# A change to a kernel

A Trainium2 kernel in raw Bass. Each change is traced through the code before it is run; then its result is given, and at the end why.

## The inputs

From the reference program:

~~~python
kernel_name = 'mk_xattn_ffn_d2_seqx_r4_28ab5e'
~~~

The reference program's inputs, by name, type and shape:

~~~text
x: float32 [4, 512, 256]
ctx_1024: float32 [4, 512, 256]
L0_xattn_Wq: float32 [256, 256]
L0_xattn_bq: float32 [256]
L0_xattn_Wk: float32 [256, 256]
L0_xattn_bk: float32 [256]
L0_xattn_Wv: float32 [256, 256]
L0_xattn_bv: float32 [256]
L0_xattn_Er: float32 [512, 16]
L0_ffn_ln1_w: float32 [256]
L0_ffn_ln1_b: float32 [256]
L0_ffn_ln2_w: float32 [256]
L0_ffn_ln2_b: float32 [256]
L0_ffn_Wqkv: float32 [256, 768]
L0_ffn_bqkv: float32 [768]
L0_ffn_Wo: float32 [256, 256]
L0_ffn_bo: float32 [256]
L0_ffn_gate_W: float32 [256, 8]
L0_ffn_fc1_w: float32 [8, 1024, 256]
L0_ffn_fc1_b: float32 [8, 1024]
L0_ffn_fc2_w: float32 [8, 256, 1024]
L0_ffn_fc2_b: float32 [8, 256]
L1_xattn_Wq: float32 [256, 16, 64]
L1_xattn_bq: float32 [16, 64]
L1_xattn_Wk: float32 [256, 16, 64]
L1_xattn_bk: float32 [16, 64]
L1_xattn_Wv: float32 [256, 16, 64]
L1_xattn_bv: float32 [16, 64]
L1_xattn_Wo: float32 [16, 64, 256]
L1_xattn_bo: float32 [256]
L1_ffn_router_w: float32 [16, 256]
L1_ffn_router_b: float32 [16]
L1_ffn_expert_w: float32 [16, 256, 256]
~~~

## The kernel

This version passes the check below. Parts that the changes do not touch are left out, as marked.

~~~python
from contextlib import ExitStack
import concourse.bass as bass
from concourse import mybir
ALU = mybir.AluOpType
ACT = mybir.ActivationFunctionType
AX = mybir.AxisListType
F32 = mybir.dt.float32
F32R = mybir.dt.float32r
BF16 = mybir.dt.bfloat16
I32 = mybir.dt.int32
P = 128
D = 256
DK = D // P
B, S = 4, 512
T = B * S
TB = T // P
RT = S // P
# ... lines 18 to 24 left out
HP = H1 // 2
# ... lines 26 to 55 left out
for _n in range(B + 3):
    T_USES += [("t", _n, _k) for _k in range(DK) if _n < B]
    T_USES += [("w", 2 * (_n - 1) + _i) for _i in range(2) if 0 <= _n - 1 < B]
    T_USES += [("i",)] * (_n == 1)
    T_USES += [("n", _n - 2, _k) for _k in range(DK) if 0 <= _n - 2 < B]
    T_USES += [("g", _n - 3)] * (_n >= 3)
T_USES += [("g", B - 1)] * (("g", B - 1) not in T_USES)
T_AT = {use: i for i, use in enumerate(T_USES)}
NTB = 4
MIX_FIRST = [0, 1, 2, 3, 4, 5, 6, 8, 9, 10, 11, 7, 12, 13, 14, 15]
def sums_order(order):
    sums = [(order[0], 0)]
    for before, tb in zip(order, order[1:]):
        sums += [(tb, 0), (before, 1)]
    return sums + [(order[-1], 1)]
SUMS0 = sums_order(MIX_FIRST)
def head_of(g, j):
    return g // 2 * 2 * HQ + 2 * j + g % 2
def columns_of(g):
    return slice(g // 2 * P, g // 2 * P + P), slice(DH0 * (g % 2), DH0 * (g % 2) + DH0)
NUA = RT * HQ // 2
A_USES = [("l", 0), ("l", 1), ("q", 0), ("k", 0), ("q", 1)] + [("v", _t) for _t in range(RT)] + [("l", 2), ("l", 3)]
for _n in range(NJ + 1):
    A_USES += [("k", (_n + 1) // 2)] * (_n % 2 == 1 and _n + 1 < NJ)
    A_USES += [("h", _n // 2 - 3)] * (_n in (8, 12, 16))
    A_USES += [("q", (_n + 4) // 2)] * (_n % 2 == 0 and _n + 4 < NJ)
    A_USES += [("h", (_n - 7) // 2)] * (_n in (7, 11, 15))
    A_USES += [("v", _n + RT)] * (_n < TB - RT)
    A_USES += [("l", _i) for _i in range(4, TB // 2)] * (_n == 0)
    A_USES += [("p", _n - 1), ("o", _n - 1)] * (_n >= 1)
A_AT = {use: i for i, use in enumerate(A_USES)}
A_W = {use: i for i, use in enumerate([_u for _u in A_USES if _u[0] != "p"])}
A_GROUPS, A_UPTO, A_BY = [], [], {"act": 0, "dve": 0}
for _t in range(NJ * NUA):
    _r, _pr = divmod(_t % NUA, 2)
    for _js in ([(0, 1)] if _r < 2 else [(0,), (1,)]):
        _who = "act" if (_r, _pr) == (3, 0) else "dve"
        A_BY[_who] += 1
        A_GROUPS.append((_t, _js, _who, A_BY[_who]))
    A_UPTO.append(len(A_GROUPS))
A_DONE = {}
for _t, _js, _who, _k in A_GROUPS:
    A_DONE.setdefault((_t // 2), {})[_who] = _k
NC1 = B * HP
NST = NC1 * RT
VG, NV1 = 4, 6
def _v_chunks(s):
    m, r = divmod(s, RT)
    if m == 0:
        return [r] if r else []
    if s < NST and r == 2 and m % VG in (2, 3) and m // VG + 1 < NC1 // VG:
        return [RT * (m // VG + 1) + m % VG - 2]
# ... lines 108 to 123 stand in the diff
COLS = {}
_at = 0
for _name, _n in [("bq0", 2), ("bk0", 2), ("ln1w", 2), ("ln1b", 2), ("ln2w", 2), ("ln2b", 2), ("bqkv", 6),
                  ("bq1", HP), ("bk1", HP)]:
    COLS[_name] = _at
    _at += _n
NCOLS = _at
def build(nc, A, out):
    with ExitStack() as ctx:
        sem = lambda name: ctx.enter_context(nc.semaphore(name))
        base = nc.sbuf_base + 31 & ~31
        at = [base]
        def region(nbytes):
            o = at[0]
            at[0] += nbytes + 31 & ~31
            assert at[0] <= nc.sbuf_usable_end, at[0]
            return o
        def place(name, shape, dt, o=None):
            n = 1
            for s in shape[1:]:
                n *= s
            nbytes = n * (2 if dt == BF16 else 4)
            return nc.alloc_sbuf_tensor_at(name, shape, dt, offset=region(nbytes) if o is None else o)
        KB = 1024
        X = place("X", [P, TB, D], F32)
        rQB = region(32 * KB)
        rKT = region(16 * KB)
        rR1 = region(32 * KB)
        NT = place("NT", [P, DK, T], F32)
        rVE = region(TB * H0 * VW0 * 4)
        rPT = region(28 * KB)
        rPb = region(8 * KB)
        rW0 = region(6 * KB)
        rWF = region(8 * KB)
        rQS = region(8 * KB)
        rnrm = region(4 * KB)
        nrm = place("nrm", [P, 4, D], F32, rnrm)
        VE = place("VE", [P, TB, H0, VW0], F32, rVE)
        Hs = place("Hs", [P, TB, D], F32, rKT)
        ON = place("ON", [P, TB, D], F32, rR1 + 16 * KB)
        EN = [place(f"EN{r}", [P, HQ, P * r + P], F32, rQB + KB * r * (r + 1)) for r in range(RT)]
        OSa = [place(f"OSa{i}", [P, S], F32, rQB + 20 * KB + 2 * KB * i) for i in range(2)]
        QPa = [place(f"QPa{i}", [P, S], F32, rQB + 24 * KB + 2 * KB * i) for i in range(3)]
        CTA = place("CTA", [P, DK, T], F32, rKT)
        SR = [place(f"SR{r}", [P, HQ, P * r + P], F32, rR1 + KB * r * (r + 1)) for r in range(RT)]
        SN = [place(f"SN{i}", [P, S], F32, rR1 + 20 * KB + 2 * KB * i) for i in range(6)]
        PTa = [[place(f"PTa{i}_{r}", [P, HQ, P * r + P], F32, rPT + 20 * KB * i + KB * r * (r + 1)) for r in range(RT)]
               for i in range(2)]
# ... lines 172 to 236 left out
        O1T = [place("O1T0", [P, HP, S], F32, rPT), place("O1T1", [P, HP, S], F32, rVE)]
# ... lines 238 to 274 left out
        PS = [PD[i // 2][:, i % 2, :] for i in range(8)]
        SB, TRA = PS[2:5], PS[5:7]
        TR1, OUT1, GB = PS[4:6], PS[6], PS[7]
        STB, MB = PS[4:7], PS[7]
        HQ8 = P // HQ
        xs = nc.dram_tensor("tokens_normalised", (T, D), F32, kind="Internal").ap()
        ys = nc.dram_tensor("pair_outputs", (NT0 * P, D), F32, kind="Internal").ap()
        rel = [[nc.dram_tensor(f"rel{i}_{r}", (P, HQ * (P * r + P)), F32, kind="Internal").ap() for r in range(RT)]
# ... lines 283 to 334 left out
        c_pv = sem("c_pv")
        c_ot = sem("c_out_copied")
# ... lines 337 to 384 left out
        def _(sp):
# ... lines 386 to 490 left out
            sp.wait_ge(c_gr, G_AT["v", NC1 // VG * RT - 1] + 1)
            for k in range(DK):
                sp.dma_start(WE0[:, :, k], mixture_weights(0, 2, k)).then_inc(ld["we0"], 16)
            sp.wait_ge(c_pv, NC1 - 1)
            for k in range(DK):
                sp.dma_start(WE[:, 2:E1 // 2, k], mixture_weights(2, E1 // 2, k)).then_inc(ld["we1"], 16)
            sp.wait_ge(c_pv, NC1)
# ... lines 498 to 505 left out
        def _(pool):
# ... lines 507 to 576 left out
            for x in range(2):
                pool.wait_ge(s_hi, B + x)
                pool.wait_ge(c_gr, G_AT["n", 2 * (B - 1) + x] + 1)
# ... lines 580 to 583 left out
        def _(pe):
# ... lines 585 to 604 left out
            def rel_scores_a(n, r):
# ... lines 606 to 608 left out
                elif q >= 2:
# ... lines 610 to 798 left out
            def other_f(use):
# ... lines 800 to 803 left out
                elif use[0] == "h":
# ... lines 805 to 975 left out
            def bank1(use):
                if G_AT[use]:
                    pe.wait_ge(c_gr, G_AT[use])
                return GB
            def keys_c(m):
                b, p = divmod(m, HP)
                if m == 0:
                    pe.wait_ge(ld["wk1"], 16)
                    pe.wait_ge(ld["ctx1_0"], 16)
                if m == HP:
                    pe.wait_ge(ld["ctx1"], 16)
                project(bank1(("k", m)), lambda k: W1[:, 1, k, p * P:p * P + P], lambda k: CT1[:, k, b * S:b * S + S], S)\
                    .then_inc(c_gw, 1)
            def queries_c(m):
                b, p = divmod(m, HP)
                if m == 0:
                    pe.wait_ge(ld["wq1"], 16)
                project(bank1(("q", m)), lambda k: W1[:, 0, k, p * P:p * P + P], lambda k: NT[:, k, b * S:b * S + S], S)\
                    .then_inc(c_gw, 1)
            def values_to_bank(i):
                g, c = divmod(i, RT)
                b, p = divmod(g * VG, HP)
                if i == 0:
                    pe.wait_ge(ld["wv1"], 16)
                if b == 1 and p == 0:
                    pe.wait_ge(ld["ctx1"], 16)
                project(bank1(("v", i)), lambda k: CT1[:, k, b * S + c * P:b * S + c * P + P],
                        lambda k: W1[:, 2, k, p * P:p * P + VG * P], VG * P).then_inc(c_gw, 1)
            def project_out(i):
                b, q = divmod(i, RT)
                pe.wait_ge(c_ot, HP * (b + 1))
                if i == 0:
                    pe.wait_ge(ld["wo1"], 16)
                bank = bank1(("o", i))
                for p in range(HP):
                    last = mm(bank[:, 0:D], O1T[b % 2][:, p, q * P:q * P + P], WO1[:, p, :], start=(p == 0),
                              stop=(p == HP - 1))
                last.then_inc(c_gw, 1)
            def scores_c(s):
                m, r = divmod(s, RT)
                if r == 0:
                    pe.wait_ge(c_gr, G_AT["q", m] + 1)
                if s >= 2:
                    pe.wait_ge(c_ex, s - 1)
                for j in range(2):
                    o = DH1 * j
                    last = mm(PD[s % 2][:, j, :], Q1[m % 2][o:o + DH1, r * P:r * P + P], K1[m % 2][o:o + DH1, :],
                              start=True, stop=True)
                last.then_inc(c_nat, 1)
            def transposes_c(s):
                pe.wait_ge(c_nm, s + 1)
                for j in range(2):
                    if s:
                        pe.wait_ge(c_ptd if j else c_pta, s)
                    for c in range(RT):
                        last = nc.tensor.transpose(TR1[j][:, c * P:c * P + P], P1[s % 4][:, j, c * P:c * P + P], idf[:])
                    last.then_inc(c_tr, 1)
            def values_c(i):
                m, c = divmod(i, RT)
                if c == 0:
                    pe.wait_ge(c_pta, RT * m + RT)
                    pe.wait_ge(c_ptd, RT * m + RT)
                    if m:
                        pe.wait_ge(c_ot, m)
                chunk = m // VG * RT + c
                if m % VG == 0:
                    pe.wait_ge(c_gr, G_AT["v", chunk] + 1)
                for j in range(2):
                    o = DH1 * j
                    last = mm(OUT1[o:o + DH1, :], V1[chunk % NV1][:, m % VG, o:o + DH1], PT1[m % 2][:, j, c, :], start=(c == 0),
                              stop=(c == RT - 1), skip_group_check=True)
                if c == RT - 1:
                    last.then_inc(c_pv, 1)
            def tokens_c(t, use, i):
                bank1((use, i))
                pe.wait_ge(ln_sem[t]["nrm"], 2 * i + 2)
                for k in range(DK):
                    for x in range(2):
                        last = nc.tensor.transpose(GB[:, (2 * k + x) * P:(2 * k + x + 1) * P],
                                                   nrm[:, (2 * i + x) % 4, k * P:k * P + P], idf[:])
                last.then_inc(c_gw, 1)
            def logits_d(b):
                bank1(("g", b))
                for q in range(RT):
                    tb = b * RT + q
                    for k in range(DK):
                        last = mm(GB[:, q * E1:q * E1 + E1], NT[:, k, tb * P:tb * P + P], RW[:, k, :], start=(k == 0),
                                  stop=(k == DK - 1), skip_group_check=True)
                last.then_inc(c_gw, 1)
            def experts_d(i, tb):
                b, q = divmod(tb, RT)
                t = slice(q * P, q * P + P)
                parts = [(NThi[b], WEhi), (NThi[b], WElo), (NTlo[b], WEhi)]
                for n, (x, w) in enumerate(parts):
                    for k in range(DK):
                        last = mm(PS[tb % 8][:].rearrange("p (e n) -> p e n", e=2), x[:, k, t], w[i][:, :, k, :], start=(n + k == 0),
                                  stop=(n + k == len(parts) + DK - 2))
                last.then_inc(s_y1, 1)
            def first_turn(tb):
                pe.wait_ge(s_ws, 1)
                pe.wait_ge(s_lo, tb // RT + 1 if tb < 14 else B + 1)
                if tb < 4:
                    pe.wait_ge(c_ex, NST - 1 if tb < 2 else NST)
                elif tb < 6:
                    pe.wait_ge(c_ptd if tb == 5 else c_pta, NST)
                elif tb == 6:
                    pe.wait_ge(c_ot, NC1)
                elif tb == 7:
                    pe.wait_ge(c_gr, N_G)
                else:
                    pe.wait_ge(s_m1, SUMS0.index((tb - 8, 1)) + 1)
                experts_d(0, tb)
            keys_c(0)
            values_to_bank(0)
# ... lines 1090 to 1119 stand in the diff
                    first_turn(1)
                if s == NST + 5:
                    first_turn(2)
                if s == AT_OUT[0]:
                    first_turn(3)
                if s == AT_OUT[1]:
                    first_turn(4)
                if s == AT_OUT[2]:
                    first_turn(5)
                if s == AT_OUT[3]:
                    first_turn(6)
                    first_turn(8)
                if s == AT_OUT[4]:
                    first_turn(9)
                if s == AT_OUT[5]:
                    first_turn(10)
                    first_turn(11)
            first_turn(7)
            for tb in range(12, TB):
                first_turn(tb)
            def turn(eq, i):
                pe.wait_ge(s_ws, eq * 2 + i + 1)
                for tb in range(TB):
                    if tb >= 8:
                        read = (2 * eq + i) * (2 * TB) + SUMS.index((tb - 8, 1)) + 1
                    elif isinstance(eq, int):
                        read = SUMS0.index((tb + 8, 1)) + 1
                    else:
                        read = (2 * eq + i - 1) * (2 * TB) + SUMS.index((tb + 8, 1)) + 1
                    pe.wait_ge(s_m1, read)
                    experts_d(i, tb)
            turn(0, 1)
            with pe.Fori(1, E1 // 4) as eq:
                for i in range(2):
                    turn(eq, i)
        @block.scalar
        def _(act):
            af = nc.scalar.activation
            act.wait_ge(s_eps, 2)
            def sqrt_a(i, tb0, tb1):
                act.wait_ge(ln_sem[0]["var"], i + 1)
                af(sd[:, tb0:tb1], mv[:, tb0:tb1, 1], ACT.Sqrt, bias=eps_c[:, 0:1]).then_inc(ln_sem[0]["sd"], 1)
            def tokens_a(i):
                act.wait_ge(a_mw, A_W["l", i] + 1)
                af(NT[:, :, 2 * i * P:2 * (i + 1) * P], MB[:].rearrange("p (k t) -> p k t", k=DK), ACT.Copy).then_inc(a_mr, 1)
            def rel_copy_first(n, r):
                q, w = n * RT + r, P * r + P
                act.wait_ge(a_e, q + 1)
                to = PTa[1][r] if n else EN[r]
                af(to[:, 0:2, :], PD[2 * q % 3][:, :, 0:w], ACT.Copy).then_inc(a_en, 1)
            def queries_a(m):
                act.wait_ge(a_mw, A_W["q", m] + 1)
                af(QPa[m % 3][:], MB[:], ACT.Identity, scale=DH0 ** -0.5, bias=bq0s[:, m % 2:m % 2 + 1])\
                    .then_inc(a_mr, 1)
            def keys_a(m):
                act.wait_ge(a_mw, A_W["k", m] + 1)
                for e in range(2):
                    last = af(Ka[(2 * m + e) % 3][:], MB[:], ACT.Identity, scale=hmask[:, e:e + 1],
                              bias=bpad[:, e, 2 + m % 2:3 + m % 2])
                last.then_inc(a_mr, 1)
            def rel_copy(n, u):
# ... lines 1181 to 1186 left out
                af(EN[r][:, h:h + 2, :], PD[0][:, :, 0:P * r + P], ACT.Copy).then_inc(a_en, 1)
            def exp_a(n, u):
                w, ku = P * (u // 2) + P, n * NSU + 2 * u
                for i in range(2):
                    act.wait_ge(a_tt, ku + i + 1)
                    sn = SN[(ku + i) % 6][:, 0:w]
                    af(sn, sn, ACT.Exp, bias=nm[:, (ku + i) % 16:(ku + i) % 16 + 1], scale=-1.0).then_inc(a_ex, 1)
            def weights_a(t):
                n, u = divmod(t, NUA)
                r, pr = divmod(u, 2)
                for i in range(A_UPTO[t - 1] if t else 0, A_UPTO[t]):
                    _, js, who, _ = A_GROUPS[i]
                    if who == "act":
# ... lines 1200 to 1205 left out
                        af(PTa[n % 2][r][:, j:j + len(js), :], TRA[i % 2][:, 0:len(js) * (r + 1) * P], ACT.Copy)\
                            .then_inc(a_pt[who], 1)
            def copy_out_a(n):
# ... lines 1209 to 1211 left out
                af(OSa[n % 2][:], MB[:], ACT.Copy).then_inc(a_mr, 1)
            def sqrt_h(b):
                act.wait_ge(ln_sem["h"]["var"], b + 1)
                t = slice(RT * b, RT * b + RT)
                af(sdh[:, 0, t], mv[:, t, 1], ACT.Sqrt, bias=eps_c[:, 0:1])
                af(sdh[:, 1, t], mv[:, t, 1], ACT.Sqrt, scale=1.0 + LN_EPS, bias=eps2_c[:, 0:1])\
                    .then_inc(ln_sem["h"]["sd"], 1)
            def tokens_h(i):
                for k in range(DK):
                    w, bcol = COLS["ln1w"] + k, COLS["ln1b"] + k
                    last = af(NT[:, k, 2 * i * P:2 * (i + 1) * P], MB[:, 2 * k * P:2 * (k + 1) * P], ACT.Identity,
# ... lines 1223 to 1227 left out
            def keys_h(bank, b, half):
                for e in range(2):
                    last = af(KP[:, 2 * half + e, b * S:b * S + S], bank[:], ACT.Identity, scale=hmask[:, e:e + 1],
                              bias=bpad[:, e, 14 + half:15 + half])
                return last
            def queries_h(bank, m):
                half = m % 2
                for e in range(2):
                    last = af(QP[(2 * m + e) % 4][:], bank[:], ACT.Identity, scale=hmask[:, e:e + 1],
# ... lines 1237 to 1295 left out
            def exp_f(s):
# ... lines 1297 to 1301 left out
                for x in range(2):
                    af(PTf[n % 2][c][:, 2 * pr + x, :], STB[(2 * s + x) % 3][:, 0:S - c * P], ACT.Exp, scale=DH0 ** -0.5)\
                        .then_inc(f_ex, 1)
            def copy_out(n):
# ... lines 1306 to 1308 left out
                af(OS[n % 2][:], MB[:], ACT.Copy).then_inc(f_mr, 1)
# ... lines 1310 to 1325 left out
            def attended_t(b, k):
                bank = t_written(act, ("t", b, k))
                af(NT[:, k, b * S:b * S + S], bank[:], ACT.Copy).then_inc(t_read(("t", b, k)), 1)
            def sqrt_t(b):
                act.wait_ge(ln_sem[2]["var"], b + 1)
                t = slice(RT * b, RT * b + RT)
                af(sd[:, t], mv[:, t, 1], ACT.Sqrt, bias=eps_c[:, 0:1]).then_inc(ln_sem[2]["sd"], 1)
            def normalised_t(b):
                bank = t_written(act, ("n", b, 0))
                w, bcol = COLS["ln2w"], COLS["ln2b"]
                af(NT[:, 0, b * S:b * S + S], bank[:], ACT.Identity, scale=cols[:, w:w + 1], bias=cols[:, bcol:bcol + 1])\
# ... lines 1337 to 1345 left out
            def tokens(j):
                act.wait_ge(s_e["xt"], j + 1)
                for k in range(DK):
                    w, bcol = COLS["ln2w"] + k, COLS["ln2b"] + k
                    last = af(xT[:, k, :], PS[0][:, k * P:k * P + P], ACT.Identity, scale=cols[:, w:w + 1],
                              bias=cols[:, bcol:bcol + 1])
                last.then_inc(s_e["xT"], 1)
            def moe0_tile(j, s, last=False):
# ... lines 1354 to 1358 left out
                for f in range(FK):
                    if f % 4 == 0:
                        act.wait_ge(s_e["f"], 2 * j + 1 + f // 4)
                    ins = af(hT[s][:, f, :], PS[1 + 2 * s + f // 4][:, f % 4 * P:f % 4 * P + P], ACT.Gelu,
# ... lines 1363 to 1369 left out
                    moe0_tile(2 * jp + s, s)
            moe0_tile(NT0 - 3, 0)
            moe0_tile(NT0 - 2, 1)
            moe0_tile(NT0 - 1, 0, last=True)
            act.wait_ge(s_rt["in0"], 1)
            af(lg2[:, :, 0:E0], lg2[:, :, 0:E0], ACT.Exp).then_inc(s_rt["exp0"], 1)
            def keys_c(m):
                act.wait_ge(c_gw, G_AT["k", m] + 1)
                c = COLS["bk1"] + m % HP
                af(K1[m % 2][:], GB[:], ACT.Identity, bias=cols[:, c:c + 1]).then_inc(c_gr, 1)
            def exp_c(s):
                act.wait_ge(c_max, s + 1)
                if s >= 4:
                    act.wait_ge(c_tr, 2 * s - 6)
                    act.wait_ge(c_rc, s - 3)
                for j in range(2):
                    last = af(P1[s % 4][:, j, :], PD[s % 2][:, j, :], ACT.Exp, bias=nm1[:, s % 4, j:j + 1],
                              accum_out=sm1[:, s % 4, j:j + 1])
                last.then_inc(c_ex, 1)
            def weights_c(s):
                m, r = divmod(s, RT)
                act.wait_ge(c_tr, 2 * s + 1)
                if r == 0 and m >= 2:
                    act.wait_ge(c_pv, m - 1)
                af(PT1[m % 2][:, 0, :, r * P:r * P + P], TR1[0][:].rearrange("p (c q) -> p c q", c=RT), ACT.Copy)\
                    .then_inc(c_pta, 1)
            def sqrt_c(t, b):
                act.wait_ge(ln_sem[t]["var"], b + 1)
                tb = slice(RT * b, RT * b + RT)
                af(sd[:, tb], mv[:, tb, 1], ACT.Sqrt, bias=eps_c[:, 0:1]).then_inc(ln_sem[t]["sd"], 1)
            def tokens_c(i):
                act.wait_ge(c_gw, G_AT["m", i] + 1)
                af(NT[:, :, 2 * i * P:2 * (i + 1) * P], GB[:].rearrange("p (k t) -> p k t", k=DK), ACT.Copy).then_inc(c_gr, 1)
            def tokens_d(i):
                act.wait_ge(c_gw, G_AT["n", i] + 1)
                bank = GB[:].rearrange("p (k t) -> p k t", k=DK)
                if i >= 2 * (B - 1):
                    x = i % 2
                    af(NThi[B - 1][:, :, 2 * P * x:2 * P * (x + 1)], bank, ACT.Copy).then_inc(s_hi, 1)
                af(NT[:, :, 2 * i * P:2 * (i + 1) * P], bank, ACT.Copy).then_inc(c_gr, 1)
            def high_part(b):
                act.wait_ge(c_gw, G_AT["q", NC1 - 1] + 1)
                act.wait_ge(c_gr, G_AT["n", 2 * b + 1] + 1)
                af(NThi[b][:], NT[:, :, b * S:b * S + S], ACT.Copy).then_inc(s_hi, 1)
            def router_exp(i, t0, t1):
                act.wait_ge(s_rt["in1"], i + 1)
                af(lg2[:, t0:t1, 0:E1], lg2[:, t0:t1, 0:E1], ACT.Exp).then_inc(s_rt["exp1"], 1)
            keys_c(0)
# ... lines 1418 to 1446 stand in the diff
        @block.vector
        def _(dve):
            v = nc.vector
            done = [0]
            def link(ins):
                done[0] += 1
                ins.then_inc(chain, 1)
                dve.wait_ge(chain, done[0])
            v.memset(VE[:, :, :, DH0:VW0], 1.0).then_inc(s_init, 1)
            v.memset(lg[:], LOW).then_inc(s_init, 1)
            def stats_a(tb0, tb1):
                for tb in range(tb0, tb1):
                    last = v.bn_stats(st[:, tb, :], X[:, tb])
                link(last)
                for tb in range(tb0, tb1):
                    last = v.bn_aggr(mv[:, tb, :], st[:, tb, :])
                last.then_inc(ln_sem[0]["var"], 1)
            def rstd_a(i, tb0, tb1):
                dve.wait_ge(ln_sem[0]["sd"], i + 1)
                link(v.reciprocal(rstd[:, tb0:tb1], sd[:, tb0:tb1]))
            def normalise_a(i):
                if i >= 2:
                    dve.wait_ge(a_mw, A_W["l", i - 2] + 1)
                for tb in (2 * i, 2 * i + 1):
                    v.tensor_scalar(nrm[:, tb % 4], X[:, tb], mv[:, tb, 0:1], rstd[:, tb:tb + 1], ALU.subtract, ALU.mult)\
                        .then_inc(ln_sem[0]["nrm"], 1)
            def rel_copy_first(n, r):
                q, w = n * RT + r, P * r + P
                dve.wait_ge(a_e, q + 1)
                to = PTa[1][r] if n else EN[r]
                v.tensor_copy(to[:, 2:4, :], PD[(2 * q + 1) % 3][:, :, 0:w]).then_inc(a_end, 1)
            dve.wait_ge(ld["x0"], 16)
            dve.wait_ge(s_init, 2)
            stats_a(0, RT)
            dve.wait_ge(ld["const"], 32)
            link(v.tensor_reduce(hmask[:], idf[:].rearrange("p (j e d) -> p e j d", e=2, j=HQ), AX.XY, ALU.add))
            v.tensor_scalar(bq0s[:], cols[:, COLS["bq0"]:COLS["bq0"] + 2], DH0 ** -0.5, None, ALU.mult).then_inc(s_bp, 1)
            for e in range(2):
                last = v.tensor_scalar(bpad[:, e, :], cols[:, 0:16], hmask[:, e:e + 1], None, ALU.mult)
            link(last)
            for e in range(2):
                v.tensor_scalar(bpad[:, e, 14:16], bpad[:, e, 14:16], hmask[:, e:e + 1], -1.0, ALU.add, ALU.add)                    .then_inc(s_bp, 1)
            rstd_a(0, 0, RT)
            normalise_a(0)
            normalise_a(1)
            dve.wait_ge(ld["x1"], 16)
            stats_a(RT, TB)
            for r in range(RT):
# ... lines 1495 to 1823 left out
            def normalise_c0(i):
# ... lines 1825 to 1828 left out
                if b:
                    dve.wait_ge(c_gw, G_AT["m", i - 2] + 1)
# ... lines 1831 to 1833 left out
            def queries_c(m):
                dve.wait_ge(c_gw, G_AT["q", m] + 1)
                c = COLS["bq1"] + m % HP
                v.tensor_scalar(Q1[m % 2][:], GB[:], cols[:, c:c + 1], DH1 ** -0.5, ALU.add, ALU.mult).then_inc(c_gr, 1)
            def values_c(i):
                dve.wait_ge(c_gw, G_AT["v", i] + 1)
                p = i // RT * VG % HP
                v.tensor_tensor(V1[i % NV1][:], GB[:].rearrange("p (g d) -> p g d", g=VG),
                                rows1[:, p * P:p * P + VG * P].rearrange("p (g d) -> p g d", g=VG), ALU.add).then_inc(c_gr, 1)
            def negmax_c(s):
                dve.wait_ge(c_nat, s + 1)
                if s >= 4:
                    dve.wait_ge(c_ex, s - 3)
                v.tensor_reduce(nm1[:, s % 4, :], PD[s % 2][:], AX.X, ALU.max, negate=True).then_inc(c_max, 1)
            def recip_c(s):
                dve.wait_ge(c_ex, s + 1)
                v.reciprocal(rc1[:, s % 4, :], sm1[:, s % 4, :]).then_inc(c_rc, 1)
            def normalise_c(s):
                dve.wait_ge(c_rc, s + 1)
                for j in range(2):
                    last = v.tensor_scalar(P1[s % 4][:, j, :], P1[s % 4][:, j, :], rc1[:, s % 4, j:j + 1], None, ALU.mult)
                last.then_inc(c_nm, 1)
            def weights_c(s):
                m, r = divmod(s, RT)
                dve.wait_ge(c_tr, 2 * s + 2)
                if r == 0 and m >= 2:
                    dve.wait_ge(c_pv, m - 1)
                v.tensor_copy(PT1[m % 2][:, 1, :, r * P:r * P + P], TR1[1][:].rearrange("p (c q) -> p c q", c=RT))\
                    .then_inc(c_ptd, 1)
            def add_out(i):
                dve.wait_ge(s_xb, i + 1)
                dve.wait_ge(c_gw, G_AT["o", i] + 1)
                v.tensor_tensor(X[:, i], GB[:, 0:D], X[:, i], ALU.add).then_inc(c_gr, 1)
            def stats_d(tb):
                dve.wait_ge(c_gr, G_AT["o", tb] + 1)
# ... lines 1869 to 1874 left out
            def normalise_d(i):
                b, x = divmod(i, 2)
                if x == 0:
                    dve.wait_ge(ln_sem[4]["sd"], b + 1)
                    link(v.reciprocal(rstd[:, RT * b:RT * b + RT], sd[:, RT * b:RT * b + RT]))
                if b:
                    dve.wait_ge(c_gw, G_AT["n", i - 2] + 1)
                for tb in (2 * i, 2 * i + 1):
                    v.tensor_scalar(nrm[:, tb % 4], X[:, tb], mv[:, tb, 0:1], rstd[:, tb:tb + 1], ALU.subtract, ALU.mult)\
                        .then_inc(ln_sem[4]["nrm"], 1)
            def logits_d(b):
                dve.wait_ge(c_gw, G_AT["g", b] + 1)
                v.tensor_tensor(lg[:, RT * b:RT * b + RT, 0:E1], GB[:, 0:RT * E1].rearrange("p (t e) -> p t e", e=E1),
                                rb_row[:].unsqueeze(1).to_broadcast([P, RT, E1]), ALU.add).then_inc(c_gr, 1)
            def gates_d(i, t0, t1):
                t, n = slice(t0, t1), t1 - t0
                dve.wait_ge(c_gr, G_AT["g", t1 // RT - 1] + 1)
                link(v.tensor_reduce(gA[:, t], lg[:, t, 0:E1], AX.X, ALU.max))
                v.tensor_tensor(lg2[:, t, 0:E1], lg[:, t, 0:E1], over(gA[:, t], E1, n), ALU.subtract)\
                    .then_inc(s_rt["in1"], 1)
                dve.wait_ge(s_rt["exp1"], i + 1)
                link(v.tensor_reduce(gA[:, t], lg2[:, t, 0:E1], AX.X, ALU.add))
                link(v.reciprocal(gB[:, t], gA[:, t]))
                link(v.tensor_tensor(lg[:, t, 0:E1], lg2[:, t, 0:E1], over(gB[:, t], E1, n), ALU.mult))
                top_mask(E1, TOP1, t0, t1)
                link(v.tensor_tensor(gat[:, t], gat[:, t], lg[:, t, 0:E1], ALU.mult))
                link(v.tensor_reduce(gA[:, t], gat[:, t], AX.X, ALU.add))
                link(v.tensor_scalar(gA[:, t], gA[:, t], EPS, None, ALU.add))
                link(v.reciprocal(gB[:, t], gA[:, t]))
                link(v.tensor_tensor(gat[:, t], gat[:, t], over(gB[:, t], E1, n), ALU.mult))
                link(v.tensor_reduce(gC[:, t], gat[:, t], AX.X, ALU.add))
                link(v.tensor_scalar(gA[:, t], gC[:, t], EPS, None, ALU.max))
                link(v.reciprocal(gB[:, t], gA[:, t]))
                link(v.tensor_tensor(gat[:, t], gat[:, t], over(gB[:, t], E1, n), ALU.mult))
                link(v.tensor_scalar(gC[:, t], gC[:, t], EPS, None, ALU.mult))
                for tb in range(t0, t1):
                    v.tensor_scalar(X[:, tb], X[:, tb], gC[:, tb:tb + 1], None, ALU.add).then_inc(s_gc, 1)
            gat_flat = gat[:].rearrange("p t e -> p (t e)")
            def split_weights(pair, i):
                if isinstance(pair, int) and pair == 0:
                    w = WE0[:]
                else:
                    w = WE[:, bass.ds(2 * pair, 2), :, :]
                v.tensor_scalar(WEhi[i][:], w, 1.0, None, ALU.mult).then_inc(s_wh, 1)
                dve.wait_ge(s_wh, pair + 1)
                v.scalar_tensor_tensor(WElo[i][:], w, 1.0, WEhi[i][:].bitcast(F32), ALU.mult, ALU.subtract)\
                    .then_inc(s_ws, 1)
            def sums_0(tb, o):
                if o == 0:
                    dve.wait_ge(s_y1, MIX_FIRST.index(tb) + 1)
                    dve.wait_ge(s_gc, tb + 1)
                else:
                    dve.wait_ge(s_m1, SUMS0.index((tb, 0)) + 1)
                v.scalar_tensor_tensor(X[:, tb], PS[tb % 8][:, o * D:o * D + D], gat[:, tb, o:o + 1], X[:, tb],
                                       ALU.mult, ALU.add).then_inc(s_m1, 1)
            dve.wait_ge(ld["rows1"], 32)
            values_c(0)
            for tb in range(RT):
                combine(tb)
# ... lines 1934 to 1959 stand in the diff
                    normalise_c0(s // 8 * 2 + s % 8 - 1)
                b, w = divmod(m - HP - 2, HP)
                if r == 0 and 0 <= b < B and w < RT:
                    stats_d(b * RT + w)
                if (r, w) in ((2, 3), (0, 4)) and 0 <= b < B:
                    normalise_d(2 * b + w - 3)
                if s == NST - 6:
                    dve.wait_ge(ld["we0"], 16 * DK)
                    dve.wait_ge(c_ot, HP * (B - 1) + 1)
                    split_weights(0, 0)
                if s == NST + 2:
                    gates_d(0, 0, 12)
                if s == AT_OUT[0] + 2:
                    sums_0(0, 0)
                    sums_0(1, 0)
                    sums_0(0, 1)
                if s == AT_OUT[1] + 2:
                    sums_0(2, 0)
                    sums_0(1, 1)
                    sums_0(3, 0)
                    sums_0(2, 1)
                if s == AT_OUT[2] + 2:
                    sums_0(4, 0)
                    sums_0(3, 1)
                if s == AT_OUT[3] + 2:
                    sums_0(5, 0)
                    sums_0(4, 1)
                if s == AT_OUT[4] + 2:
                    dve.wait_ge(ld["we1"], 16 * DK)
                    split_weights(1, 1)
                    sums_0(6, 0)
                    sums_0(5, 1)
                    sums_0(8, 0)
                    sums_0(6, 1)
                if s == AT_OUT[5] + 2:
                    sums_0(9, 0)
                    sums_0(8, 1)
                    sums_0(10, 0)
                    sums_0(9, 1)
                    sums_0(11, 0)
                    sums_0(10, 1)
            gates_d(1, 12, TB)
            sums_0(7, 0)
            sums_0(11, 1)
            sums_0(12, 0)
            sums_0(7, 1)
            sums_0(13, 0)
            sums_0(12, 1)
            sums_0(14, 0)
            sums_0(13, 1)
            sums_0(15, 0)
            sums_0(14, 1)
            sums_0(15, 1)
            def turn(eq, i, last=False):
                for tb, o in SUMS:
                    if o == 0:
                        dve.wait_ge(s_y1, (2 * eq + i) * TB + tb + 1)
# ... lines 2017 to 2031 left out
def kernel(**inputs):
# ... lines 2033 to 2038 left out
    packed = np.concatenate([
        col(x["L0_xattn_bq"], 2), col(x["L0_xattn_bk"], 2), col(x["L0_ffn_ln1_w"], 2), col(x["L0_ffn_ln1_b"], 2),
        col(x["L0_ffn_ln2_w"], 2), col(x["L0_ffn_ln2_b"], 2), col(x["L0_ffn_bqkv"], 6),
        col(x["L1_xattn_bq"], HP), col(x["L1_xattn_bk"], HP)], axis=1)
# ... lines 2043 to 2070 left out
    for name, a in arrays.items():
        a = np.ascontiguousarray(a)
        given[f"in_{name}"] = a
        A[name] = nc.dram_tensor(f"in_{name}", a.shape, mybir.dt.from_np(a.dtype), kind="ExternalInput").ap()
    out = nc.dram_tensor("out_0", (T, D), F32, kind="ExternalOutput").ap()
# ... lines 2076 to 2078 left out
~~~

## The check

Each version is built for the chip and then run in the instruction-level simulator with its race detector on. The run must end, and the outputs must be finite and agree with the reference within bounds. A version can fail by a data race, a semaphore race, a deadlock, NaN or inf, wrong values, a read of memory that it has not written, or a refusal by the build. The simulator fills memory that was never written with NaN and refuses most reads of bytes that still belong to an earlier tile.

## Change 1, to the kernel above

~~~diff
--- before.py
+++ after.py
@@ -108,16 +108,15 @@
     if s < NST and r >= 2 and m % VG == 0:
         return [RT * (m // VG) + r]
     return []
-C_USES = [("k", 0), ("v", 0), ("m", 0), ("m", 1), ("q", 0)]
-for _s in range(NST + 40):
-    _m, _r = divmod(_s, RT)
-    _b, _w = divmod(_m - HP - 1, HP)
-    C_USES += [("kq"[_r:_r + 1], _m + 1)] * (_r < 2 and _m + 1 < NC1)
-    C_USES += [("v", _i) for _i in _v_chunks(_s)]
-    C_USES += [("m", _m)] * (_r == 3 and 2 <= _m < 2 * B)
-    C_USES += [("o", _b * RT + _w)] * (_r == 3 and 0 <= _b < B and _w < RT)
-    C_USES += [("n", 2 * _b + _w - 4)] * (_r == 3 and 0 <= _b < B and _w in (4, 5))
-    C_USES += [("g", _b)] * (_r == 3 and 0 <= _b < B and _w == 6)
+def _uses_c(s):
+    m, r = divmod(s, RT)
+    b, w = divmod(m - HP - 1, HP)
+    uses = [("kq"[r:r + 1], m + 1)] * (r < 2 and m + 1 < NC1) + [("v", i) for i in _v_chunks(s)]
+    uses += [("m", m)] * (r == 3 and 2 <= m < 2 * B) + [("o", b * RT + w)] * (r == 3 and 0 <= b < B and w < RT)
+    return uses + [("n", 2 * b + w - 4)] * (r == 3 and 0 <= b < B and w in (4, 5)) + [("g", b)] * (r == 3 and 0 <= b < B and w == 6)
+C_STEP = [_uses_c(_s) for _s in range(NST + 40)]
+C_PAIR = [C_STEP[_s] + C_STEP[_s + 1] for _s in range(0, NST, 2)]
+C_USES = [("k", 0), ("v", 0), ("m", 0), ("m", 1), ("q", 0)] + [_use for _uses in C_STEP for _use in _uses]
 G_AT = {_use: _i for _i, _use in enumerate(C_USES)}
 N_G = len(C_USES)
 AT_OUT = [NST + RT + 7 + RT * _w for _w in range(7)]
@@ -1090,30 +1089,46 @@
             for i in range(2):
                 tokens_c(3, "m", i)
             queries_c(0)
-            for s in range(NST + 40):
-                m, r = divmod(s, RT)
-                if s < NST:
-                    scores_c(s)
-                if 2 <= s < NST + 2:
+            def to_bank(use):
+                kind, i = use
+                if kind == "k":
+                    keys_c(i)
+                elif kind == "q":
+                    queries_c(i)
+                elif kind == "v":
+                    values_to_bank(i)
+                elif kind == "m":
+                    tokens_c(3, "m", i)
+                elif kind == "o":
+                    project_out(i)
+                elif kind == "n":
+                    tokens_c(4, "n", i)
+                else:
+                    logits_d(i)
+            for s in range(0, NST, 2):
+                uses = C_PAIR[s // 2]
+                scores_c(s)
+                scores_c(s + 1)
+                if s >= 2 and not uses:
                     transposes_c(s - 2)
-                if 6 <= s < NST + 6:
+                if s >= 6:
                     values_c(s - 6)
-                if r == 0 and ("k", m + 1) in G_AT:
-                    keys_c(m + 1)
-                if r == 1 and ("q", m + 1) in G_AT:
-                    queries_c(m + 1)
-                for i in _v_chunks(s):
-                    values_to_bank(i)
-                if r == 3 and 2 <= m < 2 * B:
-                    tokens_c(3, "m", m)
-                if r == 3:
-                    b, w = divmod(m - HP - 1, HP)
-                    if ("o", b * RT + w) in G_AT and w < RT:
-                        project_out(b * RT + w)
-                    if 0 <= b < B and w in (4, 5):
-                        tokens_c(4, "n", 2 * b + w - 4)
-                    if 0 <= b < B and w == 6:
-                        logits_d(b)
+                    values_c(s - 5)
+                if s >= 2 and uses:
+                    transposes_c(s - 2)
+                for use in uses[:1]:
+                    to_bank(use)
+                if s >= 2:
+                    transposes_c(s - 1)
+                for use in uses[1:]:
+                    to_bank(use)
+            for s in range(NST, NST + 40):
+                if s < NST + 2:
+                    transposes_c(s - 2)
+                if s < NST + 6:
+                    values_c(s - 6)
+                for use in C_STEP[s]:
+                    to_bank(use)
                 if s == NST:
                     first_turn(0)
                 if s == NST + 1:
@@ -1418,29 +1433,52 @@
             sqrt_c(3, 0)
             for i in range(2):
                 tokens_c(i)
-            for s in range(NST + 40):
+            def outputs_c(m):
+                b, p = divmod(m, HP)
+                act.wait_ge(c_pv, m + 1)
+                af(O1T[b % 2][:, p, :], OUT1[:], ACT.Copy).then_inc(c_ot, 1)
+            def from_bank(use):
+                kind, i = use
+                if kind == "k":
+                    keys_c(i)
+                elif kind == "m":
+                    tokens_c(i)
+                elif kind == "n":
+                    tokens_d(i)
+            for s in range(0, NST, 2):
+                uses = C_PAIR[s // 2]
                 m, r = divmod(s, RT)
-                if s < NST:
-                    exp_c(s)
-                if 2 <= s < NST + 2:
+                if r == 2 and m >= 2:
+                    outputs_c(m - 2)
+                exp_c(s)
+                exp_c(s + 1)
+                if s >= 2:
                     weights_c(s - 2)
-                if r == 0 and ("k", m + 1) in G_AT:
-                    keys_c(m + 1)
-                if r == 1 and 2 <= m < NC1 + 2:
-                    b, p = divmod(m - 2, HP)
-                    act.wait_ge(c_pv, m - 1)
-                    af(O1T[b % 2][:, p, :], OUT1[:], ACT.Copy).then_inc(c_ot, 1)
+                for use in uses[:1]:
+                    from_bank(use)
+                if s >= 2:
+                    weights_c(s - 1)
+                for use in uses[1:]:
+                    from_bank(use)
                 if s in (8, 16, 24):
                     sqrt_c(3, s // 8)
-                if r == 3 and 2 <= m < 2 * B:
-                    tokens_c(m)
+                b, w = divmod(m - HP - 1, HP)
+                if r == 0 and 0 <= b < B and w == 4:
+                    sqrt_c(4, b)
+                if m == NC1 - 1:
+                    for i in range(2 * (r // 2), min(2 * (r // 2) + 2, B - 1)):
+                        high_part(i)
+            for s in range(NST, NST + 40):
+                m, r = divmod(s, RT)
+                if s < NST + 2:
+                    weights_c(s - 2)
+                if r == 1 and m < NC1 + 2:
+                    outputs_c(m - 2)
+                for use in C_STEP[s]:
+                    from_bank(use)
                 b, w = divmod(m - HP - 1, HP)
                 if r == 1 and 0 <= b < B and w == 4:
                     sqrt_c(4, b)
-                if r == 3 and 0 <= b < B and w in (4, 5):
-                    tokens_d(2 * b + w - 4)
-                if m == NC1 - 1 and r < B - 1:
-                    high_part(r)
                 if s == NST + 3:
                     router_exp(0, 0, 12)
             router_exp(1, 12, TB)
@@ -1934,26 +1972,39 @@
             for i in range(2):
                 normalise_c0(i)
             queries_c(0)
+            def from_bank(use):
+                kind, i = use
+                if kind == "q":
+                    queries_c(i)
+                elif kind == "v":
+                    values_c(i)
+                elif kind == "o":
+                    add_out(i)
+                elif kind == "g":
+                    logits_d(i)
             for s in range(NST + 40):
                 m, r = divmod(s, RT)
-                if s < NST:
+                if s < NST and s % 2 == 0:
+                    uses = C_PAIR[s // 2]
                     negmax_c(s)
-                if 1 <= s < NST + 1:
-                    recip_c(s - 1)
-                if 1 <= s < NST + 1:
-                    normalise_c(s - 1)
-                if 2 <= s < NST + 2:
+                    negmax_c(s + 1)
+                    recip_c(s)
+                    normalise_c(s)
+                    if s >= 2:
+                        weights_c(s - 2)
+                    recip_c(s + 1)
+                    normalise_c(s + 1)
+                    for use in uses[:1]:
+                        from_bank(use)
+                    if s >= 2:
+                        weights_c(s - 1)
+                    for use in uses[1:]:
+                        from_bank(use)
+                if NST <= s < NST + 2:
                     weights_c(s - 2)
-                if r == 1 and ("q", m + 1) in G_AT:
-                    queries_c(m + 1)
-                for i in _v_chunks(s):
-                    values_c(i)
-                if r == 3:
-                    b, w = divmod(m - HP - 1, HP)
-                    if ("o", b * RT + w) in G_AT and w < RT:
-                        add_out(b * RT + w)
-                    if 0 <= b < B and w == 6:
-                        logits_d(b)
+                if s >= NST:
+                    for use in C_STEP[s]:
+                        from_bank(use)
                 if 1 <= m < 2 * B - 1 and m % 2:
                     combine(RT * ((m + 1) // 2) + r)
                 if s in (9, 10, 17, 18, 25, 26):
~~~

### Trace

1. Hunks, in order.
 - Hunk 1: `C_USES` is rebuilt from `_uses_c`, giving `C_STEP` per step and `C_PAIR` per two steps. It indexes bank `GB` (PS[7]) and its semaphores `c_gw`, `c_gr`.
 - Hunk 2 (PE): steps below NST go two at a time. Order in a pair that has bank uses: two scores (PD[0], PD[1]), two values (OUT1), transposes (TR1[0], TR1[1]), with the first bank use between `transposes_c(s - 2)` and `transposes_c(s - 1)` and the others after.
 - Hunk 3 (ACT): pairs of `exp_c`, `weights_c` and bank reads. `outputs_c` moves to the head of the r == 2 pair, `sqrt_c(4, b)` from r == 1 to r == 0, and `high_part` is regrouped.
 - Hunk 4 (DVE): on even s, two `negmax_c`, then recip, normalise, weights and bank reads of the pair. The rest of the loop (`normalise_c0`, `stats_d`, `normalise_d`, gates, sums) still follows that block per s.

2. Use order. Each old step gave k or q, then v, m, o, n, g. `_uses_c` returns the same order. `C_PAIR[j]` is step 2j followed by 2j+1, and PE, ACT and DVE all walk it in that order. `bank1` waits `c_gr >= G_AT[use]`, so GB is held by one use at a time, and each use has one reader that increments `c_gr`. For `m == 0`, pair 0 is [k1, q1, v1] and pair 2 is [v2, v3]. The numbering agrees.

3. Scores and PD. Could `scores_c(s + 1)`, now issued early, overwrite a live bank? It waits `c_ex >= s`, meaning exp(s-1), the last reader of PD[(s+1)%2]; exp(s-1) itself waited for `c_max`, so negmax has read too. Trip s = 4: scores(4) needs exp(2) and scores(5) needs exp(3), both in ACT's pair 2. Closed by `pe.wait_ge(c_ex, s - 1)`.

4. P1, nm1, sm1 (four slots). exp(s+1) waits `c_tr >= 2(s+1) - 6 = 2s - 4`, which is transposes(s-3), in PE pair s-2. It also waits `c_rc >= s - 2`, recip(s-3). negmax(s+1) waits `c_ex >= s - 2`, exp(s-3). The slots are protected and all these producers lie in earlier pairs.

5. Values and OUT1. At s = 4m+6, values(4m) needs `c_ot >= m`, which is outputs_c(m-1). ACT issues that first in the same pair, waiting `c_pv >= m` from values(4m-1), which is `values_c(s - 5)` in PE pair 4m+4. There is no cycle. The wait `c_pta >= 4m+4` needs weights(4m+3), which is s-3, in the previous pair. PT1: weights(4m) in pair 4m+2 waits `c_pv >= m - 1`; values(4m-5) is in PE pair 4m. Closed.

6. V1's six slots. Chunk 4g+3 at step 16g+3 reuses the slot of chunk 4(g-1)+1, whose last reader is values(16g-3), now `values_c(s - 5)` in pair 16g+2. PE issues it before the bank uses of that pair. The Trainium skill says MATMULs start and complete in program order, so the `c_gw` seen by DVE implies that read is done. K1 and Q1 follow the same argument: scores of m-1 precede the k and q uses of pair 4m.

7. Core loop with use 0 in the middle. PE transposes(s-1) needs normalise(s-1), from the previous pair, and weights(s-2) on both readers; ACT and DVE issue weights(s-2) before use 0. DVE drains use 0 after normalise(s+1), which needs exp(s+1), not transposes(s-1). So k, q, v and o as first use do not close a cycle among the printed waits. For o, `s_xb` is raised in lines left out, so nothing is claimed there.

8. Which uses need data that DVE makes outside the pair block? "m" and "n": `tokens_c` waits `ln_sem[t]["nrm"] >= 2 * i + 2`. For "m": i = 2 is a use in step 11 (pair 10) while `normalise_c0(2)` is at s = 9; i = 3 is in pair 14, normalised at s = 10; i = 4 is in pair 18, normalised at s = 17; i = 5 is in pair 22, normalised at 18; i = 6 and 7 repeat this from 25 and 26. All are issued in earlier DVE iterations. No cycle.

9. For "n": HP's definition depends on a line left out, so it is first kept symbolic. `_uses_c` places ("n", 2b) at r == 3 with `m - HP - 1 = HP*b + 4`, that is m = HP*b + HP + 5. DVE issues `normalise_d(2 * b + w - 3)` at `(r, w) == (2, 3)` with `m - HP - 2 = HP*b + 3`: the same m, r = 2. Before the change the normalise stood in step r = 2 and its use in step r = 3. Now both fall in one pair, starting at s = 4m + 2.

10. Is ("n", 0) the first use of its pair? Step r = 2 offers no k or q (`r < 2`) and no "m", "o" or "n" (`r == 3`). A v chunk would need m%4 in (2, 3) or 0. `values_to_bank` takes VG = 4 pairs of HP at a time, which fits HP a multiple of 4; HP = 8 then gives m = 13, m%4 = 1: no chunk. Step r = 3 has "m" only for m < 2*B = 8, "o" only for w < 4 (here w = 4), and then ("n", 0). So `C_PAIR[27] = [("n", 0)]` for s = 54, inside the pair loop as NST = 128.

11. PE at s = 54: scores(54), scores(55), values(48), values(49), transposes(52), then `to_bank(("n", 0))`, which is `pe.wait_ge(ln_sem[4]["nrm"], 2)`, and only after it `transposes_c(53)`.

12. DVE at s = 54: negmax(54), negmax(55), recip(54), normalise(54), weights(52), recip(55), normalise(55), `from_bank(("n", 0))`, which does nothing on DVE, then `weights_c(53)`: `dve.wait_ge(c_tr, 2 * s + 2)` = 108. Only below that block comes `normalise_d(0)`, whose two tensor_scalars increment `ln_sem[4]["nrm"]`.

13. Could anything else release either wait? `c_tr` reaches 106 after transposes(52); counts 107 and 108 come only from transposes(53), behind PE's stopped wait. In the printed lines `ln_sem[4]["nrm"]` rises only in `normalise_d`; the first call is i = 0, behind DVE's stopped wait. ACT stops too, in `tokens_d(0)`, waiting for `c_gw`. PE waits for DVE and DVE for PE: a cycle independent of timing.

14. Neighbouring moves. `sqrt_c(4, 0)` at m = 13, r = 0 waits for stats_d(3), issued by DVE after the pair-52 block, whose weights(51) needs only PE pair 52; it completes. ("n", 1) is in pair 58 and normalise_d(1) at s = 56, so that one would be fine. The tail from NST on uses single steps as before.

15. Weighing: buffer reuse and bank order hold in the places tested, and no earlier race was found in the printed lines. The certain fault is the cycle at s = 54 between `tokens_c(4, "n", 0)` placed before `transposes_c(53)` on PE, and `weights_c(53)` placed before `normalise_d(0)` on DVE. The forecast is a run that stops there and never ends.

Verdict before the run: it deadlocks (chance of passing: 3 in 100).

### Result

The version deadlocked.

~~~text
DeadlockException: Deadlock detected!
simulate(): machine quiescent with 22 timeline(s) still parked — deadlock:
  core 0 I-12320: parked on SemWait { wait: SyncWait { sync_type: semaphore, id: 189, ant_name: Some("c_bank_written"), wait_mode: sem_ge_imm, wait_value: Some(59), wait_reg: None }, receive_overhead_ns: 8 }
  core 0 I-1551: parked on SemWait { wait: SyncWait { sync_type: semaphore, id: 249, ant_name: Some("moe1_tokens_high"), wait_mode: sem_ge_imm, wait_value: Some(1), wait_reg: None }, receive_overhead_ns: 35 }
  core 0 I-16640: parked on SemWait { wait: SyncWait { sync_type: semaphore, id: 184, ant_name: Some("c_transposed"), wait_mode: sem_ge_imm, wait_value: Some(108), wait_reg: None }, receive_overhead_ns: 7 }
[cut]
~~~

## Trying a fix

Steps 11 to 13 found this. "c_transposed" at 108 is the `2 * s + 2` of `weights_c(53)`; "c_bank_written" at 59 is `G_AT["n", 0] + 1` in `tokens_d(0)`. The message is cut. `normalise_d` must precede the pair's DVE block, also for ("n", 2) and ("n", 4).

~~~diff
--- before.py
+++ after.py
@@ -1985,4 +1985,7 @@
             for s in range(NST + 40):
                 m, r = divmod(s, RT)
+                b, w = divmod(m - HP - 2, HP)
+                if (r, w) in ((2, 3), (0, 4)) and 0 <= b < B:
+                    normalise_d(2 * b + w - 3)
                 if s < NST and s % 2 == 0:
                     uses = C_PAIR[s // 2]
@@ -2013,6 +2016,4 @@
                 if r == 0 and 0 <= b < B and w < RT:
                     stats_d(b * RT + w)
-                if (r, w) in ((2, 3), (0, 4)) and 0 <= b < B:
-                    normalise_d(2 * b + w - 3)
                 if s == NST - 6:
                     dve.wait_ge(ld["we0"], 16 * DK)
~~~

`normalise_d(0)` now precedes `weights_c(53)`, so PE's use can run before `transposes_c(53)`. Its own wait is met by `sqrt_c(4, 0)` in ACT's pair 52, after `stats_d(3)` on DVE at s = 52; neither needs pair 54. Steps 86 and 118 repeat this. The `nrm` slots keep their `c_gw` wait, and no semaphore count changes. The remaining risk is a race or a wait in left-out lines, late in the loop, that the deadlock hid. Chance of passing: 84 in 100.

The patched version passed the check.

The run confirms that the cycle is gone and no other fault shows in the simulator; the patched version was not run on a chip. It cures the fault. "must precede the pair's DVE block" is too strict: preceding `weights_c(s - 1)` suffices, or PE could issue the "n" use after `transposes_c(s - 1)`. Given up: `negmax_c(54)` now queues behind the `sd` wait. `normalise_d(1)` moved ahead of its block without need.

## Why change 1 failed

Each engine has its own instruction stream, and a `wait_ge` in it holds what the code issues behind it on that engine.

In the passing kernel `normalise_d(0)` ran in DVE's step 54. `weights_c(53)` and the token transposes came in step 55, after `transposes_c(53)` on PE.

The waits would hang a chip too (not run): the Trainium skill's hang guide names unsatisfiable waits as a cause.

The trace in hindsight. The forecast was right, for the real cause. Steps 11 to 13 decided it, after step 10 had found `("n", 0)` alone in its pair.

Step 10 took HP = 8 from a guess, since the line that sets H1 is left out. The message's 59 fits it, because 58 uses precede `("n", 0)` with that value (5 initial uses, 14 k, 14 q, 6 m, 4 o, 15 v). Step 7 left `s_xb` open; the patched version, which keeps PE's order, settles that it causes no deadlock there. Step 14's reading that `("n", 1)` at pair 58 follows `normalise_d(1)` at s = 56 still holds in the patched version, where that call only moves to the head of the same iteration.

To carry over. When a software pipeline is regrouped into pairs of steps, check for each use moved between two stages of PE work that the engine which makes the use's input, here DVE, issues it before its own wait on the later PE stage, also where that input is produced by lines of the loop outside the regrouped block.
